# A change to a kernel

A Trainium2 kernel in raw Bass. Each change is traced through the code before it is run; then its result is given, and at the end why.

## The inputs

The reference program's inputs, by name, type and shape:

~~~text
x: float32 [6250, 64]
src: int32 [206250]
dst: int32 [206250]
edge_type_65: int32 [206250]
L0_gnn_W: float32 [2, 65, 64, 64]
L0_gnn_root: float32 [2, 64, 64]
L0_gnn_bias: float32 [2, 64]
L0_gnn_res_W: float32 [2, 64, 64]
L0_gnn_res_b: float32 [2, 64]
L1_gnn_W1: float32 [64, 64]
L1_gnn_b1: float32 [64]
L1_gnn_W2: float32 [64, 64]
L1_gnn_b2: float32 [64]
L1_gnn_gamma: float32 [64]
L1_gnn_beta: float32 [64]
L2_gnn_W1: float32 [64, 128]
L2_gnn_as1: float32 [2, 64]
L2_gnn_ad1: float32 [2, 64]
L2_gnn_b1: float32 [128]
L2_gnn_W2: float32 [128, 128]
L2_gnn_as2: float32 [2, 64]
L2_gnn_ad2: float32 [2, 64]
L2_gnn_b2: float32 [64]
L3_gnn_W1_l: float32 [64, 128]
L3_gnn_b1: float32 [128]
L3_gnn_W1_r: float32 [64, 128]
L3_gnn_W2_l: float32 [128, 64]
L3_gnn_b2: float32 [64]
L3_gnn_W2_r: float32 [128, 64]
~~~

## The kernel

This version passes the check below. Parts that the changes do not touch are left out, as marked.

~~~python
import struct
import concourse.bass as bass
from concourse import mybir
from contextlib import ExitStack, contextmanager
P = 128
N = 6250
E = 206250
D = 64
R = 65
NB = -(-N // P)
LAST = N - (NB - 1) * P
PADNODE = NB * P
# ... lines 13 to 15 left out
UNIT = 2
GRP = 8
GU = GRP // UNIT
PAIRS = -(-(-(-EC // UNIT) + KEYS) // (2 * GU))
# ... lines 20 to 41 left out
def later(i):
    return not (isinstance(i, int) and i == 0)
def rounds(eng, n, body):
    body(0)
    with eng.Fori(1, n) as i:
        body(i)
class Order:
    def __init__(self, eng, sem, base=0):
        self.eng, self.sem, self.base, self.n = eng, sem, base, 0
# ... lines 51 to 54 left out
class Chip:
    def __init__(self, nc, ctx):
        self.nc, self.ctx = nc, ctx
        self.stages = 0
        self.block = self.buffers = None
        self.quad = ctx.enter_context(nc.psum_tensor("quad", [P, 2048], fp32))
        self.bank = [self.quad[:, i * 512:(i + 1) * 512] for i in range(4)]
        self.bank += [ctx.enter_context(nc.psum_tensor(f"bank{i}", [P, 512], fp32)) for i in range(4, 8)]
# ... lines 63 to 130 left out
        self.block = c.keep(f"{name}_block", [1, LISTS], i32)
# ... lines 132 to 139 left out
class Network:
# ... lines 141 to 156 left out
            def _(dve):
                v.memset(keyv[:, ETAIL:EC], PADNODE).then_inc(filled, 1)
                v.memset(othv[:, ETAIL:EC], PADNODE - 2).then_inc(filled, 1)
                v.memset(relv[:, ETAIL:EC], R).then_inc(filled, 1)
                v.memset(ping[0][:, EC + UNIT * NB:COLS], TAILWORD).then_inc(filled, 1)
            @block.sync
            def _(sp):
                sp.wait_ge(filled, len(self.sources) + 1)
                for dst_sb, src_dram in self.sources:
                    sp.dma_start(dst_sb[0:P - 1, :],
                                 src_dram[0:(P - 1) * EC].rearrange("(p c) -> p c", c=EC)).then_inc(loaded, 16)
                    sp.dma_start(dst_sb[P - 1:P, 0:ETAIL],
                                 src_dram[(P - 1) * EC:E].rearrange("(p c) -> p c", p=1)).then_inc(loaded, 16)
    def run(self, ping, words, tmp):
# ... lines 171 to 174 left out
        with c.scope() as sb:
# ... lines 176 to 186 left out
            with c.stage(name, "step", "totalled", "summed", "sorted", "turned", "lifted",
# ... lines 188 to 191 left out
                def _(pool):
                    nc.gpsimd.iota(chunkno[:, :], pattern=[[1, GROUPS]], base=0, channel_multiplier=GROUPS,
                                   allow_small_or_imprecise_dtypes=True).then_inc(numbered, 1)
# ... lines 195 to 208 left out
                def _(dve):
# ... lines 210 to 242 left out
                    done, lift, cur = [0, 0], [0, 0], [0, 0]
# ... lines 244 to 248 left out
                    def stage(halves, bit):
                        nonlocal n
                        lo, hi = HALF * halves[0], HALF * (halves[-1] + 1)
# ... lines 252 to 273 left out
                    def turn(k, h, back):
                        lift[h], cur[h] = turn_of(k, h, back), cur[h] ^ 1
# ... lines 276 to 325 left out
                    last = f1.rearrange("p (g e) -> p g e", e=P)[:, :, P - 1]
# ... lines 327 to 332 left out
                    dve.wait_ge(lifted, turn_of(TOP, 1, False))
# ... lines 334 to 345 left out
                def _(pe):
                    pe.wait_ge(totalled, NB)
                    nc.tensor.matmul(overall, c.ones[:, :], total[:, :], start=True, stop=True).then_inc(summed, 1)
                    def turn(h, at, buffer):
                        pe.wait_ge(sort, at)
                        for g in range(h * GROUPS // 2, (h + 1) * GROUPS // 2):
                            last = nc.tensor.transpose(quad[:, g * P:(g + 1) * P], ping[buffer][:, g * P:(g + 1) * P],
                                                       c.ident[:, :])
                        last.then_inc(turned, 1)
# ... lines 355 to 362 left out
                def _(act):
                    def lift(k, h, back):
                        act.wait_ge(turned, turn_of(k, h, back))
                        lo, hi = h * HALF, (h + 1) * HALF
                        src = quad[:, lo:hi]
                        if back:
                            to = ping[phase_buffer(k) ^ ((k - 7) % 2) ^ 1][:, lo:hi]
                            nc.scalar.activation(to, src, ACT.Copy).then_inc(lifted, 1)
                        elif k == TOP:
                            to = words[:, :].rearrange("p (a g) -> p g a", g=GROUPS)
                            nc.scalar.activation(to[:, h * GROUPS // 2:(h + 1) * GROUPS // 2, :],
                                                 src.rearrange("p (g a) -> p g a", a=P), ACT.Copy).then_inc(lifted, 1)
                        else:
# ... lines 376 to 380 left out
                            nc.scalar.activation(d[:, :, same_sign, :], s[:, :, same_sign, :], ACT.Copy)
                            nc.scalar.activation(d[:, :, other_sign, :], s[:, :, other_sign, :], ACT.Copy,
                                                 scale=-1.0).then_inc(lifted, 1)
                    for h in range(2):
                        lift(FREE, h, False)
                    for k in range(FREE + 1, TOP + 1):
                        for h in range(2):
                            lift(k, h, True)
                        for h in range(2):
                            lift(k, h, False)
def unit_blocks(nc, which, row, g):
    return nc.values_load_multi_w_load_instructions(row[0:1, bass.ds(g * GU, GU)], engines=(which,), min_val=0,
# ... lines 393 to 397 left out
def pipeline(eng, step, drain=None):
    def both(i):
        step(i, 0, i, 1)
        step(i, 1, i + 1, 0)
    rounds(eng, PAIRS - 1, both)
    step(PAIRS - 1, 0, PAIRS - 1, 1)
    step(PAIRS - 1, 1, None, None)
    if drain:
        drain(PAIRS - 1, 1)
def two_ahead(eng, step):
# ... lines 408 to 410 left out
    rounds(eng, PAIRS - 1, both)
    step(PAIRS - 1, 0, None)
    step(PAIRS - 1, 1, None)
def before(i, h):
    return (i, 0) if h else (i - 1, 1)
def gather_groups(nc, pool, table, idx, ib, G, gathered, free, copied, started):
# ... lines 417 to 432 left out
    def two(j):
        one(j * 2, not later(j), 0, True)
        one(j * 2 + 1, False, 1, True)
    bring(0, 0)
    rounds(pool, PAIRS // 2, two)
    one(PAIRS - 1, False, 0, False)
    for h in range(2):
        pool.wait_ge(gathered[h], 16 * GRP * PAIRS)
def edge_pass(c, name, table, idx, edges, acc, adj):
    nc = c.nc
    width = table.shape[-1]
    with (c.scope() as sb,
          c.stage(name, "gathered0", "gathered1", "used0", "used1", "copied", "started", "marked0", "marked1",
                  "weighed0", "weighed1", "added") as (
                      block, gathered0, gathered1, used0, used1, copied, started, marked0, marked1,
                      weighed0, weighed1, added)):
        gathered, used, marked, weighed = (gathered0, gathered1), (used0, used1), (marked0, marked1), (weighed0, weighed1)
        G = sb(f"{name}_G", [P, 2, GRP, width], fp32)
        onehot = sb(f"{name}_onehot", [P, 2, GRP, P], fp32)
        ib = sb(f"{name}_ib", [P, 2, 2 * GRP], i32)
        rows = sb(f"{name}_rows", [P, 2, GRP, width], fp32)
        base = adj.start
        @block.gpsimd
        def _(pool):
            gather_groups(nc, pool, table, idx, ib, G, gathered,
                          [[(weighed[h], 1)] for h in range(2)], copied, started)
        @block.vector
        def _(dve):
            def mark(i, h):
                if later(i):
                    dve.wait_ge(used[h], i)
                nc.vector.tensor_tensor(onehot[:, h, :, :], same(c.iota, GRP),
                                        per_chunk(edges.local, i * (2 * GRP) + h * GRP, P),
                                        ALU.is_equal).then_inc(marked[h], 1)
            def weigh(i, h):
                dve.wait_ge(gathered[h], i * (16 * GRP) + 16 * GRP)
                nc.vector.tensor_tensor(rows[:, h, :, :], G[:, h, :, :],
                                        per_chunk(edges.weight, i * (2 * GRP) + h * GRP, width),
                                        ALU.mult).then_inc(weighed[h], 1)
            def add(i, h):
                b = unit_blocks(nc, dve.engine, edges.block, i * 2 + h)
                dve.wait_ge(used[h], i + 1)
                o = Order(dve, added, i * (2 * GU) + h * GU)
                for u in range(GU):
                    at = acc[:, bass.ds(b[u], 1), :]
# ... lines 478 to 510 stand in the diff
                for h in range(2):
                    adj.lift(act, i * 2 + (base + h), h, not later(i))
            rounds(act, PAIRS, lift)
        @block.sync
        def _(sp):
            def send(i):
                for h in range(2):
                    adj.send(sp, i * 2 + (base + h), h, not later(i))
            rounds(sp, PAIRS, send)
SLOTS_A = 33 * P
SQ = SLOTS_A // P
BATCH = 8
ROWD = NB * P
assert CH + TILES + 1 <= SLOTS_A
class Adjacency:
    def __init__(self, c, sb, sorted_words, chunk_ends, sd, ds):
        self.c, self.words, self.ends, self.sd, self.ds = c, sorted_words, chunk_ends, sd, ds
        self.src = sb("adj_src", [P, SLOTS_A], bf16)
        self.dst = sb("adj_dst", [P, SLOTS_A], bf16)
        self.keep = sb("adj_keep", [P, SLOTS_A], fp32)
        self.at = sb("adj_at", [1, SLOTS_A], i32)
        self.iotab = sb("adj_iota", [P, P], bf16)
    def prepare(self, counts, places):
        c, nc, v = self.c, self.c.nc, self.c.nc.vector
        with (nc.sbuf_tensor("slot_ends", [P, CH], fp32) as ends,
              nc.sbuf_tensor("slot_under", [P, CH], fp32) as under,
              nc.sbuf_tensor("slot_no", [P, SQ], fp32) as no,
              nc.sbuf_tensor("slot_turn", [P, SQ], i32) as turn,
              nc.sbuf_tensor("slot_count", [P, SQ], fp32) as count,
              nc.sbuf_tensor("slot_next", [P, SQ], fp32) as after,
              nc.sbuf_tensor("slot_counti", [P, SQ], i32) as counti,
              nc.sbuf_tensor("slot_f", [P, 6, SQ], fp32) as f,
              nc.sbuf_tensor("slot_i", [P, SQ], i32) as i,
              nc.sbuf_tensor("slot_rows", [P, SQ, 2, P], fp32) as rows,
              nc.sbuf_tensor("slot_running", [P, SLOTS_A], fp32) as running,
              c.stage("slots", "numbered", "ended", "step", "countout", "countin", "gathered", "based", "turned",
                      "lifted", "placeout", "placein") as (
                          block, numbered, ended, step, countout, countin, gathered, based, turned, lifted,
                          placeout, placein)):
            @block.gpsimd
            def _(pool):
                nc.gpsimd.iota(no[:, :], pattern=[[1, SQ]], base=0, channel_multiplier=SQ,
                               allow_small_or_imprecise_dtypes=True).then_inc(numbered, 1)
                nc.gpsimd.iota(turn[:, :], pattern=[[1, SQ]], base=0, channel_multiplier=SQ).then_inc(numbered, 1)
                pool.wait_ge(countout, 1)
                for q in range(SQ):
                    nc.gpsimd.indirect_dma_start(rows[:, q, :, :].rearrange("p t e -> p (t e)"), None, self.words,
# ... lines 558 to 577 left out
            def _(dve):
# ... lines 579 to 586 left out
                tile, strip, low, sign, code, base = (f[:, n, :] for n in range(6))
                o.link(v.tensor_tensor(tile, no[:, :], count[:, :], ALU.subtract))
                o.link(v.tensor_scalar(base, tile, float(P), None, ALU.mult))
# ... lines 590 to 597 left out
                o.link(v.tensor_scalar(turn[:, :], turn[:, :], 31, None, ALU.bitwise_and))
                o.link(v.tensor_scalar(code, turn[:, :], float(NB * ROWD), None, ALU.add))
# ... lines 600 to 610 left out
                v.tensor_tensor(rows[:, :, 0, :], rows[:, :, 0, :],
                                base.rearrange("p (q a) -> p q a", a=1).to_broadcast([P, SQ, P]),
                                ALU.subtract).then_inc(based, 1)
                dve.wait_ge(lifted, SQ)
            @block.tensor
            def _(pe):
                pe.wait_ge(based, 1)
                for q in range(SQ):
                    if q >= 2:
                        pe.wait_ge(lifted, q - 1)
                    for t in range(2):
                        last = nc.tensor.transpose(c.bank[q % 2][:, t * P:(t + 1) * P], rows[:, q, t, :], c.ident[:, :])
                    last.then_inc(turned, 1)
            @block.scalar
            def _(act):
                for q in range(SQ):
                    act.wait_ge(turned, q + 1)
                    for t, out in enumerate((self.src, self.dst)):
                        last = nc.scalar.activation(out[:, :].rearrange("p (s q) -> p q s", q=SQ)[:, q, :],
                                                    c.bank[q % 2][:, t * P:(t + 1) * P], ACT.Copy)
                    last.then_inc(lifted, 1)
    def begin(self, sb):
# ... lines 633 to 636 left out
        self.marked, self.made, self.joined, self.turned, self.lifted, self.started = (
            c.nc.alloc_semaphore(f"adj_{s}") for s in ("marked", "made", "joined", "turned", "lifted", "started"))
        self.sems = [self.marked, self.made, self.joined, self.turned, self.lifted, self.started]
        self.start = self.end = 0
        self.sent = self.tsent = None
    def phase(self, name, batches):
# ... lines 643 to 646 left out
        self.sent = [c.nc.alloc_semaphore(f"adj_{name}_sent{h}") for h in range(2)]
        self.tsent = [c.nc.alloc_semaphore(f"adj_{name}_tsent{h}") for h in range(2)]
        self.sems += self.sent + self.tsent
    def finish(self):
        self.c.clear(self.sems)
    def landed(self, eng, now, earlier, a, h, first):
        if not first:
            eng.wait_ge(now[h], (a - h - self.start) * (8 * BATCH))
        elif self.start:
            eng.wait_ge(earlier[h], self.earlier_total)
# ... lines 657 to 665 left out
    def mark(self, dve, a, h, first):
        c, v = self.c, self.c.nc.vector
        if not (first and self.start == 0):
            dve.wait_ge(self.made, a - 1)
        for t, values in enumerate((self.src, self.dst)):
            last = v.tensor_tensor(self.marks[:, h, t, :, :], same(self.iotab, BATCH),
                                   values[:, self.batch(a)].rearrange("p (k a) -> p k a", a=1).to_broadcast([P, BATCH, P]),
                                   ALU.is_equal)
        last.then_inc(self.marked, 1)
    def join(self, dve, a, h, first):
# ... lines 676 to 686 left out
    def products(self, pe, a, h, first):
        c, nc = self.c, self.c.nc
        pe.wait_ge(self.marked, a + 1)
        pe.wait_ge(self.joined, a * BATCH + BATCH)
        for k in range(BATCH):
            last = nc.tensor.matmul(c.bank[k // 4][:, (k % 4) * P:(k % 4 + 1) * P], self.marks[:, h, 0, k, :],
                                    self.marks[:, h, 1, k, :], start=True, stop=True)
        last.then_inc(self.made, 1)
    def turn(self, pe, a, h, first):
        c, nc = self.c, self.c.nc
        pe.wait_ge(self.joined, a * BATCH + 2 * BATCH)
        if not (first and self.start == 0 and h == 0):
            pe.wait_ge(self.lifted, a * 2)
        for k in range(BATCH):
            last = nc.tensor.transpose(c.bank[2 + k // 4][:, (k % 4) * P:(k % 4 + 1) * P], self.tile[:, h, k, :],
                                       c.ident[:, :])
        last.then_inc(self.turned, 1)
    def lift(self, act, a, h, first):
# ... lines 705 to 724 left out
STRIPS = ((0, 28), (28, NB))
def dense_pass(c, name, rows_of, src, acc, hollow=False):
    nc = c.nc
    wide = max(hi - lo for lo, hi in STRIPS)
    with (c.scope() as sb,
# ... lines 730 to 732 left out
        rows = sb(f"{name}_rows", [P, 3, wide, P], fp32)
        sums = sb(f"{name}_sums", [D, NB * P], fp32)
        steps = [(w, k) for w in range(len(STRIPS)) for k in range(NB)]
        def banks(w):
            lo, hi = STRIPS[w]
            return [(m, lo + 4 * m, min(hi, lo + 4 * m + 4)) for m in range(-(-(hi - lo) // 4))]
        @block.sync
        def _(sp):
            for n, (w, k) in enumerate(steps):
                lo, hi = STRIPS[w]
                if n >= 3:
                    sp.wait_ge(used, n - 2)
                sp.dma_start(rows[:, n % 3, 0:hi - lo, :], rows_of(k, lo, hi)).then_inc(loaded[n % 3], 16)
        @block.vector
        def _(dve):
            if hollow:
                done = 0
                for n, (w, k) in enumerate(steps):
                    lo, hi = STRIPS[w]
# ... lines 752 to 759 left out
        def _(act):
            n = 0
            for w, (lo, hi) in enumerate(STRIPS):
                act.wait_ge(used, NB * (w + 1))
                for m, b0, b1 in banks(w):
                    nc.scalar.activation(sums[:, b0 * P:b1 * P], c.bank[m][0:D, 0:(b1 - b0) * P], ACT.Copy
                                         ).then_inc(lifted, 1)
        @block.tensor
        def _(pe):
            hollows = 0
            for n, (w, k) in enumerate(steps):
                lo, hi = STRIPS[w]
# ... lines 772 to 777 left out
                for m, b0, b1 in banks(w):
                    last = nc.tensor.matmul(c.bank[m][0:D, 0:(b1 - b0) * P], src[:, k, :],
# ... lines 780 to 787 left out
def relation_weights(c, edges, counts):
    nc = c.nc
    HB = GRP // 2
    with c.scope() as sb:
        onehot = sb("cw_onehot", [P, 2, GRP, P], bf16)
# ... lines 793 to 801 left out
        with c.stage("count", "used0", "used1", "marked0", "marked1", "added", "cleared") as (
                block, used0, used1, marked0, marked1, added, cleared):
            used, marked = (used0, used1), (marked0, marked1)
            @block.vector
            def _(dve):
                nc.vector.memset(counts[:, :, :], 0.0).then_inc(cleared, 1)
                dve.wait_ge(cleared, 1)
                def mark(i, h):
                    if later(i):
                        dve.wait_ge(used[h], i)
                    mark_node(i, h)
                    mark_relation(i, h).then_inc(marked[h], 1)
# ... lines 814 to 821 left out
                def step(i, h, ni, nh):
                    if ni is not None:
                        mark(ni, nh)
                    add(i, h)
# ... lines 826 to 828 left out
            def _(pe):
                def products(i):
                    for h in range(2):
# ... lines 832 to 834 left out
                        for k in range(GRP):
                            u = k // UNIT
                            last = nc.tensor.matmul(c.bank[h][:, u * R:(u + 1) * R], onehot[:, h, k, :],
# ... lines 838 to 841 left out
        with c.stage("weigh", "marked0", "marked1", "turned0", "turned1", "spread0", "spread1", "looked0",
                     "looked1", "picked") as (block, marked0, marked1, turned0, turned1, spread0, spread1,
                                              looked0, looked1, pick):
            marked, turned, spread, looked = (marked0, marked1), (turned0, turned1), (spread0, spread1), (looked0, looked1)
            @block.vector
            def _(dve):
                def mark(i, h):
                    if later(i):
                        dve.wait_ge(turned[h], i)
                    mark_node(i, h).then_inc(marked[h], 1)
# ... lines 852 to 861 left out
                def step(i, h, ni):
                    if ni is not None:
                        mark(ni, h)
                    choose(i, h)
                    if ni is not None:
                        mark_relation(ni, h)
# ... lines 868 to 875 left out
            def _(act):
                def spread_out(i):
                    for h in range(2):
                        act.wait_ge(turned[h], i + 1)
                        if later(i):
                            act.wait_ge(looked[h], i)
                        nc.scalar.activation(onehotT[:, h, :, :].rearrange("p k n -> p (k n)"),
                                             c.bank[6 + h][:, :].bitcast(bf16), ACT.Copy).then_inc(spread[h], 1)
                rounds(act, PAIRS, spread_out)
            @block.tensor
            def _(pe):
                def turn(i, h):
                    pe.wait_ge(marked[h], i + 1)
                    if later(i):
                        pe.wait_ge(spread[h], i)
                    for k in range(GRP):
                        last = nc.tensor.transpose(c.bank[6 + h][:, :].bitcast(bf16)[:, k * P:(k + 1) * P],
                                                   onehot[:, h, k, :], c.identb[:, :])
                    last.then_inc(turned[h], 1)
                def look(i, h):
# ... lines 896 to 899 left out
                    for k in range(GRP):
                        at = (k % HB) * R
                        last = nc.tensor.matmul(c.bank[2 + 2 * h + k // HB][:, at:at + R], onehotT[:, h, k, :],
                                                counts[:, bass.ds(b[k // UNIT], 1), :].rearrange("p a r -> p (a r)"),
                                                start=True, stop=True)
                    last.then_inc(looked[h], 1)
                def step(i, h, ni):
                    look(i, h)
                    if ni is not None:
                        turn(ni, h)
# ... lines 910 to 912 left out
                pe.wait_ge(pick, PAIRS * 6)
def block_rounds(eng, one):
# ... lines 915 to 917 left out
    rounds(eng, NB // 2, both)
    if NB % 2:
        one(NB // 2, 0)
def node_product(c, name, src, weight, out):
    nc = c.nc
    K, M = src.shape[-1], weight.shape[-1]
    with (nc.sbuf_tensor(f"{name}_x", [P, 2, P], fp32) as xb,
          nc.sbuf_tensor(f"{name}_xT", [K, 2, P], fp32) as xT,
# ... lines 926 to 928 left out
        taken, turned, lifted = (taken0, taken1), (turned0, turned1), (lifted0, lifted1)
        made, stored = (made0, made1), (out0, out1)
        @block.gpsimd
        def _(pool):
            nc.gpsimd.memset(xb[:, :, :], 0.0).then_inc(blanked, 1)
        @block.scalar
        def _(act):
            def take(i, h):
                if later(i):
                    act.wait_ge(turned[h], i)
                nc.scalar.activation(xb[:, h, 0:K], src[:, bass.ds(i * 2 + h, 1), :].rearrange("p a k -> p (a k)"),
                                     ACT.Copy).then_inc(taken[h], 1)
            act.wait_ge(blanked, 1)
            block_rounds(act, take)
        @block.vector
        def _(dve):
            def lift(i, h):
                dve.wait_ge(turned[h], i + 1)
                if later(i):
                    dve.wait_ge(made[h], i)
                nc.vector.tensor_copy(xT[:, h, :], c.bank[h][0:K, 0:P]).then_inc(lifted[h], 1)
            def store(i, h):
                dve.wait_ge(made[h], i + 1)
                nc.vector.tensor_copy(out[:, bass.ds(i * 2 + h, 1), :],
                                      c.bank[2 + h][:, 0:M].rearrange("p (a m) -> p a m", a=1)).then_inc(stored[h], 1)
            def one(i, h):
                lift(i, h)
                if later(i) or h:
# ... lines 957 to 960 left out
        def _(pe):
            def turn(i, h):
                pe.wait_ge(taken[h], i + 1)
                if later(i):
                    pe.wait_ge(lifted[h], i)
                nc.tensor.transpose(c.bank[h][:, 0:P], xb[:, h, :], c.ident[:, :]).then_inc(turned[h], 1)
            def product(i, h):
                pe.wait_ge(lifted[h], i + 1)
                if later(i):
                    pe.wait_ge(stored[h], i)
                nc.tensor.matmul(c.bank[2 + h][:, 0:M], xT[:, h, :], weight, start=True, stop=True).then_inc(made[h], 1)
            def one(i, h):
                turn(i, h)
                if later(i) or h:
# ... lines 975 to 977 left out
PIECES = 10
PW = R * D // PIECES
assert PW * PIECES == R * D and PW <= 512
PAIRED = KEYS // 2
TRING = 3
class RelationTable:
    def __init__(self, c, name, src, weight, table, sb):
        self.c, self.name, self.src, self.weight, self.table = c, name, src, weight, table
        self.xT = sb(f"{name}_xT", [P, 2, P], fp32)
        self.w = sb(f"{name}_w", [P, R * D], fp32)
        self.y = sb(f"{name}_y", [P, 2, R * D], fp32)
        with c.stage(name, "weights", "turned", "lifted", "made", "moved", "sent0", "sent1") as (block, *sems):
            self.sems = sems
    def blocks(self, pair):
        return [2 * pair + h for h in range(2) if 2 * pair + h < NB]
    def run(self, lo, hi, adj=None):
        c, nc = self.c, self.c.nc
        weights, turned, lifted, made, moved, sent0, sent1 = self.sems
        sent, xT, y = (sent0, sent1), self.xT, self.y
        def bank(n):
            return c.bank[5 + n % TRING][:, 0:PW]
        def turned_into(pair):
            return c.bank[4][:, (pair % 2) * P:(pair % 2 + 1) * P]
        with c.stage(f"{self.name}run") as (block,):
            @block.sync
            def _(sp):
                if lo == 0:
                    for h in range(2):
                        sp.dma_start(self.w[h * D:(h + 1) * D, :].rearrange("d (r k) -> d r k", k=D),
                                     self.weight.rearrange("r d k -> d r k")).then_inc(weights, 16)
                for pair in range(lo, hi):
                    for b in self.blocks(pair):
                        if adj:
                            adj.send(sp, adj.start + 2 * b, 0, b == 0)
                        sp.wait_ge(moved, (b + 1) * PIECES)
                        sp.dma_start(self.table[b * P:(b + 1) * P, :], y[:, b % 2, :]).then_inc(sent[b % 2], 16)
                        if adj:
                            adj.send(sp, adj.start + 2 * b + 1, 1, b == 0)
# ... lines 1016 to 1041 stand in the diff
                    if pair >= 2:
                        pe.wait_ge(lifted, pair - 1)
                    nc.tensor.transpose(turned_into(pair), self.src[:, 2 * pair:2 * pair + 2, :].rearrange("p b d -> p (b d)"),
# ... lines 1045 to 1050 stand in the diff
                        h = b % 2
                        if h == 0:
                            pe.wait_ge(lifted, pair + 1)
                        if h == 1 and pair + 1 < hi:
                            turn(pair + 1)
                        for j in range(PIECES):
                            n = b * PIECES + j
                            if n >= TRING:
                                pe.wait_ge(moved, n - TRING + 1)
# ... lines 1060 to 1075 stand in the diff
        def _(dve):
            o = Order(dve, stepped)
            work(c.nc.vector, o.link)
def load(c, name, *pairs):
    with c.stage(name, "moved") as (block, moved):
        @block.sync
        def _(sp):
            for dst, src in pairs:
                sp.dma_start(dst, src).then_inc(moved, 16)
            sp.wait_ge(moved, 16 * len(pairs))
def over(vec, n):
    return vec.rearrange("p (a w) -> p a w", a=1).to_broadcast([P, n, vec.shape[-1]])
def inner(col, w):
    return col.rearrange("p (n a) -> p n a", a=1).to_broadcast([P, col.shape[-1], w])
def layer_norm(c, name, x, h, eps=1e-5):
    nc = c.nc
    with (nc.sbuf_tensor(f"{name}_sq", [P, NB, D], fp32) as sq,
          nc.sbuf_tensor(f"{name}_sum", [P, NB], fp32) as total,
          nc.sbuf_tensor(f"{name}_mean", [P, NB], fp32) as mean,
          nc.sbuf_tensor(f"{name}_sd", [P, NB], fp32) as sd,
          c.stage(name, "step", "var", "root") as (block, stepped, var, root)):
        @block.vector
        def _(dve):
            v = nc.vector
            o = Order(dve, stepped)
            X = x[:, 0:NB, :]
            o.link(v.tensor_tensor(X, X, h, ALU.add))
            o.link(v.tensor_reduce(total[:, :], X, AX.X, ALU.add))
            o.link(v.tensor_scalar(mean[:, :], total[:, :], 1.0 / D, None, ALU.mult))
            o.link(v.tensor_tensor(X, X, inner(mean[:, :], D), ALU.subtract))
            o.link(v.tensor_tensor(sq[:, :, :], X, X, ALU.mult))
            o.link(v.tensor_reduce(total[:, :], sq[:, :, :], AX.X, ALU.add))
            v.tensor_scalar(total[:, :], total[:, :], 1.0 / D, float(eps), ALU.mult, ALU.add).then_inc(var, 1)
            dve.wait_ge(root, 1)
            o.link(v.reciprocal(sd[:, :], sd[:, :]))
            o.link(v.tensor_tensor(X, X, inner(sd[:, :], D), ALU.mult))
        @block.scalar
        def _(act):
            act.wait_ge(var, 1)
            nc.scalar.activation(sd[:, :], total[:, :], ACT.Sqrt).then_inc(root, 1)
def gat_max(c, name, table, edges, best, asrc, spill, room):
    nc = c.nc
    G2 = 2 * GRP
    with (c.scope() as sb,
# ... lines 1120 to 1124 left out
        gathered, marked, spilled = (gathered0, gathered1), (marked0, marked1), (spilled0, spilled1)
        shifted, turned = (shifted0, shifted1), (turned0, turned1)
# ... lines 1127 to 1129 left out
        alpha = room.rearrange("p b w -> p (b w)")[:, 0:4 * GRP * P].rearrange(
            "p (h u d k n) -> p h u d k n", h=2, u=GU, d=2, k=UNIT)
        top = sb(f"{name}_top", [P, 2, GU, 2], fp32)
        @block.gpsimd
        def _(pool):
            gather_groups(nc, pool, table, edges.node, ib, G, gathered,
                          [[(shifted[h], 1), (kept[h], 1), (spilled[h], 16)] for h in range(2)], copied, started)
        @block.sync
        def _(sp):
            def out(i):
                for h in range(2):
                    sp.wait_ge(gathered[h], i * (16 * GRP) + 16 * GRP)
                    sp.dma_start(spill[bass.ds(i * 2 + h, 1), :, :].rearrange("a p w -> p (a w)"),
                                 G[:, h, :, :].rearrange("p k w -> p (k w)")).then_inc(spilled[h], 16)
            rounds(sp, PAIRS, out)
            for h in range(2):
                sp.wait_ge(spilled[h], 16 * PAIRS)
        @block.vector
        def _(dve):
            def mark(i, h):
                if later(i):
                    dve.wait_ge(shifted[h], i)
                nc.vector.tensor_tensor(other[:, h, :, :], same(c.iota, GRP), per_chunk(edges.local, i * G2 + h * GRP, P),
                                        ALU.not_equal).then_inc(marked[h], 1)
            def reduce(i, h):
                b = unit_blocks(nc, dve.engine, edges.block, i * 2 + h)
                dve.wait_ge(turned[h], i + 1)
                o = Order(dve, maxed, i * (2 * (GU + 1)) + h * (GU + 1))
                for u in range(GU):
                    last = nc.vector.tensor_reduce(top[:, h, u, :], c.bank[4 * h + u][:, :].rearrange(
                        "p (d e) -> p d e", d=2), AX.X, ALU.max)
                o.link(last)
                for u in range(GU):
                    at = best[:, bass.ds(b[u], 1), :]
                    o.link(nc.vector.tensor_tensor(at, at, top[:, h, u:u + 1, :], ALU.max))
            def step(i, h, ni, nh):
                if ni is not None:
                    mark(ni, nh)
                dve.wait_ge(gathered[h], i * (16 * GRP) + 16 * GRP)
                nc.vector.tensor_copy(asrc[:, bass.ds(i * G2 + h * GRP, GRP), :],
                                      G[:, h, :, 2 * HW:GW]).then_inc(kept[h], 1)
                reduce(i, h)
            mark(0, 0)
            pipeline(dve, step)
        @block.scalar
        def _(act):
            def shift(i):
                for h in range(2):
                    act.wait_ge(marked[h], i + 1)
                    act.wait_ge(gathered[h], i * (16 * GRP) + 16 * GRP)
                    if later(i):
                        act.wait_ge(turned[h], i)
                    for k in range(GRP):
                        for d in range(2):
                            last = nc.scalar.activation(alpha[:, h, k // UNIT, d, k % UNIT, :], other[:, h, k, :],
                                                        ACT.Identity, scale=NEG,
                                                        bias=G[:, h, k, 2 * HW + d:2 * HW + d + 1])
                    last.then_inc(shifted[h], 1)
            rounds(act, PAIRS, shift)
        @block.tensor
        def _(pe):
            def turn(i):
                for h in range(2):
                    pe.wait_ge(shifted[h], i + 1)
                    if later(i):
                        pe.wait_ge(maxed, i * (2 * (GU + 1)) - (GU + 1) * (2 - h) + 1)
                    for u in range(GU):
                        for d in range(2):
                            for k in range(UNIT):
                                at = (d * UNIT + k) * P
                                last = nc.tensor.transpose(c.bank[4 * h + u][:, at:at + P], alpha[:, h, u, d, k, :],
                                                           c.ident[:, :])
                    last.then_inc(turned[h], 1)
            rounds(pe, PAIRS, turn)
def gat_pass(c, name, spill, edges, asrc, node, acc, room):
# ... lines 1205 to 1207 left out
    with c.scope() as sb, c.stage(name, *names, "added", "logits") as (block, *sems):
        loaded, used, marked, turned, spread, looked, ready, exped, weighed, lifted = (
            tuple(sems[2 * n:2 * n + 2]) for n in range(10))
        added, logits = sems[20:]
        room = room.rearrange("p b w -> p (b w)")
        rows, weighted, marks = 2 * GRP * GW, 4 * GRP * HW, 2 * GRP * P
# ... lines 1214 to 1216 left out
        onehot = sb(f"{name}_onehot", [P, 2, GRP, P], bf16)
# ... lines 1218 to 1228 left out
        def _(sp):
            def bring(i):
                for h in range(2):
                    if later(i):
                        sp.wait_ge(weighed[h], i)
# ... lines 1234 to 1238 left out
        def _(dve):
            def mark(i, h):
                if later(i):
                    dve.wait_ge(turned[h], i)
                    dve.wait_ge(lifted[h], i)
                nc.vector.tensor_tensor(onehot[:, h, :, :], same(c.iota, GRP),
                                        per_chunk(edges.local, i * (2 * GRP) + h * GRP, P),
                                        ALU.is_equal).then_inc(marked[h], 1)
# ... lines 1247 to 1258 left out
            def weigh(i, h):
# ... lines 1260 to 1268 left out
            def blocks(i, h):
                return unit_blocks(nc, dve.engine, edges.block, i * 2 + h)
# ... lines 1271 to 1291 left out
        def _(act):
# ... lines 1293 to 1298 left out
            def weigh(i, h):
                act.wait_ge(ready[h], i + 1)
                if later(i):
                    act.wait_ge(weighed[h], i)
                nc.scalar.activation(e[:, h, :, :], logit[:, h, :, :], ACT.Exp).then_inc(exped[h], 1)
            def lift(i, h):
                act.wait_ge(marked[h], i + 1)
                if later(i):
                    act.wait_ge(used[h], i)
                nc.scalar.activation(onehot32[:, h, :, :], onehot[:, h, :, :], ACT.Copy).then_inc(lifted[h], 1)
            def step(i, h, ni, nh):
                weigh(i, h)
                if ni is not None:
                    spread_out(ni, nh)
                lift(i, h)
# ... lines 1314 to 1316 left out
        def _(pe):
            def turn(i, h):
                pe.wait_ge(marked[h], i + 1)
                if later(i):
                    pe.wait_ge(spread[h], i)
                for k in range(GRP):
                    last = nc.tensor.transpose(turnbank(h)[:, k * P:(k + 1) * P], onehot[:, h, k, :], c.identb[:, :])
                last.then_inc(turned[h], 1)
            def look(i, h):
# ... lines 1326 to 1329 left out
                for k in range(GRP):
                    last = nc.tensor.matmul(nodeof[h][:, k, :], onehotT[:, h, k, :],
# ... lines 1332 to 1334 left out
            def total(i, h):
# ... lines 1336 to 1339 left out
                for k in range(GRP):
                    last = nc.tensor.matmul(sums(h, k // UNIT), onehot32[:, h, k, :], x[:, h, k, :],
                                            start=k % UNIT == 0, stop=k % UNIT == UNIT - 1)
                last.then_inc(used[h], 1)
            def step(i, h, ni, nh):
                look(i, h)
                if ni is not None:
                    turn(ni, nh)
                if later(i) or h:
                    total(*before(i, h))
# ... lines 1350 to 1353 left out
def rgcn(c, x, edges, W, root, bias, res_W, res_b, ytab, out, adj):
    nc = c.nc
    h = x
    for l in range(2):
# ... lines 1358 to 1361 left out
        with (nc.sbuf_tensor(f"rg_acc{l}", [P, KEYS, D], fp32) as acc,):
# ... lines 1363 to 1365 left out
            with (nc.sbuf_tensor(f"rg_w{l}", [D, 2 * D], fp32) as w,
                  nc.sbuf_tensor(f"rg_b{l}", [P, 2 * D], fp32) as b,
                  nc.sbuf_tensor(f"rg_t{l}", [P, NB, 2 * D], fp32) as t):
# ... lines 1369 to 1379 left out
def gin(c, x, rows_of, W1, b1, W2, b2, gamma, beta, out, eps=1e-5):
    nc = c.nc
    with (nc.sbuf_tensor("gi_acc", [P, KEYS, D], fp32) as acc,
          nc.sbuf_tensor("gi_w", [D, 2 * D], fp32) as w,
          nc.sbuf_tensor("gi_v", [P, 4, D], fp32) as vec,
          nc.sbuf_tensor("gi_m", [P, 4, D], fp32) as m,
          nc.sbuf_tensor("gi_sq", [P, NB, D], fp32) as sq):
# ... lines 1387 to 1421 left out
            def _(pe):
                for n in range(2):
                    pe.wait_ge(part, n + 1)
                    nc.tensor.matmul(c.bank[n][:, 0:D], c.ones[:, :], m[:, 2 * n, :], start=True,
                                     stop=True).then_inc(whole, 1)
            @block.scalar
            def _(act):
                act.wait_ge(var, 1)
                nc.scalar.activation(m[:, 0, :], m[:, 3, :], ACT.Sqrt).then_inc(sqrt, 1)
def gat_layer(c, name, src, W, a_s, a_d, edges, gtab, spill, acc):
    nc = c.nc
    with (nc.sbuf_tensor(f"{name}_node", [P, KEYS, 4], fp32) as node,
          nc.sbuf_tensor(f"{name}_parts", [P, KEYS, 12], bf16) as parts,
          nc.sbuf_tensor(f"{name}_alpha", [P, NB, 4], fp32) as alpha,
# ... lines 1436 to 1486 left out
            def _(act):
                act.wait_ge(ready, 1)
                nc.scalar.activation(self_e[:, :, :], self_l[:, :, :], ACT.Exp).then_inc(exped, 1)
# ... lines 1490 to 1610 left out
                def _(sp):
                    adj.all_sent(sp)
# ... lines 1613 to 1646 left out
~~~

## The check

Each version is built for the chip and then run in the instruction-level simulator with its race detector on. The run must end, and the outputs must be finite and agree with the reference within bounds. A version can fail by a data race, a semaphore race, a deadlock, NaN or inf, wrong values, a read of memory that it has not written, or a refusal by the build. The simulator fills memory that was never written with NaN and refuses most reads of bytes that still belong to an earlier tile.

## Change 1, to the kernel above

~~~diff
--- before.py
+++ after.py
@@ -478,33 +478,35 @@
                     o.link(nc.vector.tensor_tensor(at, at, c.bank[4 + h][:, u * width:(u + 1) * width].rearrange(
                         "p (a w) -> p a w", a=1), ALU.add))
             def step(i, h, ni, nh):
+                weigh(i, h)
+                adj.join(dve, i * 2 + (base + h), h, not later(i))
                 if ni is not None:
+                    adj.mark(dve, i * 2 + (base + h + 1), nh, not later(i) and h == 0)
                     mark(ni, nh)
                 if later(i) or h:
                     add(*before(i, h))
-                weigh(i, h)
-                adj.mark(dve, i * 2 + (base + h), h, not later(i))
-                adj.join(dve, i * 2 + (base + h), h, not later(i))
             if base == 0:
                 adj.clear_first(dve)
             mark(0, 0)
+            adj.mark(dve, base, 0, True)
             pipeline(dve, step, add)
         @block.tensor
         def _(pe):
-            def products(i):
-                for h in range(2):
-                    pe.wait_ge(marked[h], i + 1)
-                    pe.wait_ge(weighed[h], i + 1)
-                    if later(i):
-                        pe.wait_ge(added, i * (2 * GU) - GU + h * GU)
-                    for k in range(GRP):
-                        u = k // UNIT
-                        last = nc.tensor.matmul(c.bank[4 + h][:, u * width:(u + 1) * width], onehot[:, h, k, :],
-                                                rows[:, h, k, :], start=k % UNIT == 0, stop=k % UNIT == UNIT - 1)
-                    last.then_inc(used[h], 1)
-                    adj.products(pe, i * 2 + (base + h), h, not later(i))
-                    adj.turn(pe, i * 2 + (base + h), h, not later(i))
-            rounds(pe, PAIRS, products)
+            def step(i, h, ni, nh):
+                pe.wait_ge(marked[h], i + 1)
+                pe.wait_ge(weighed[h], i + 1)
+                if later(i):
+                    pe.wait_ge(added, i * (2 * GU) - GU + h * GU)
+                for k in range(GRP):
+                    u = k // UNIT
+                    last = nc.tensor.matmul(c.bank[4 + h][:, u * width:(u + 1) * width], onehot[:, h, k, :],
+                                            rows[:, h, k, :], start=k % UNIT == 0, stop=k % UNIT == UNIT - 1)
+                last.then_inc(used[h], 1)
+                adj.turn(pe, i * 2 + (base + h), h, not later(i))
+                if ni is not None:
+                    adj.products(pe, i * 2 + (base + h + 1), nh, False)
+            adj.products(pe, base, 0, True)
+            pipeline(pe, step)
         @block.scalar
         def _(act):
             def lift(i):
@@ -1016,26 +1018,28 @@
                 if hi == PAIRED:
                     sp.wait_ge(sent[0], 16 * (NB // 2 + NB % 2))
                     sp.wait_ge(sent[1], 16 * (NB // 2))
-            @block.scalar
-            def _(act):
-                def lift(pair):
-                    act.wait_ge(turned, pair + 1)
-                    if pair >= 2:
-                        act.wait_ge(made, (pair - 1) * 2 * PIECES)
-                    nc.scalar.activation(xT[:, pair % 2, :], turned_into(pair), ACT.Copy).then_inc(lifted, 1)
-                lift(lo)
-                for pair in range(lo, hi):
-                    for b in self.blocks(pair):
-                        for j in range(PIECES):
-                            n = b * PIECES + j
-                            act.wait_ge(made, n + 1)
-                            if j == 0 and b >= 2:
-                                act.wait_ge(sent[b % 2], 16 * (b // 2))
-                            nc.scalar.activation(y[:, b % 2, j * PW:(j + 1) * PW], bank(n), ACT.Copy).then_inc(moved, 1)
-                            if j == 1 and b % 2 == 1 and pair + 1 < hi:
-                                lift(pair + 1)
-                            if adj and j % 5 == 4:
-                                adj.lift(act, adj.start + 2 * b + j // 5, j // 5, b == 0)
+            def lift(eng, copy, pair):
+                eng.wait_ge(turned, pair + 1)
+                if pair >= 2:
+                    eng.wait_ge(made, (pair - 1) * 2 * PIECES)
+                copy(xT[:, pair % 2, :], turned_into(pair)).then_inc(lifted, 1)
+            def evict(eng, copy, b, j):
+                eng.wait_ge(made, b * PIECES + j + 1)
+                if j == 0 and b >= 2:
+                    eng.wait_ge(sent[b % 2], 16 * (b // 2))
+                copy(y[:, b % 2, j * PW:(j + 1) * PW], bank(b * PIECES + j)).then_inc(moved, 1)
+            if adj is None:
+                @block.scalar
+                def _(act):
+                    def copy(out, data):
+                        return nc.scalar.activation(out, data, ACT.Copy)
+                    lift(act, copy, lo)
+                    for pair in range(lo, hi):
+                        for b in self.blocks(pair):
+                            for j in range(PIECES):
+                                evict(act, copy, b, j)
+                                if j == 1 and b % 2 == 1 and pair + 1 < hi:
+                                    lift(act, copy, pair + 1)
             @block.tensor
             def _(pe):
                 def turn(pair):
@@ -1045,6 +1049,8 @@
                                         c.ident[:, :]).then_inc(turned, 1)
                 if lo == 0:
                     pe.wait_ge(weights, 32)
+                if adj:
+                    adj.products(pe, adj.start, 0, True)
                 turn(lo)
                 for pair in range(lo, hi):
                     for b in self.blocks(pair):
@@ -1060,16 +1066,30 @@
                             nc.tensor.matmul(bank(n), xT[h * D:(h + 1) * D, pair % 2, :],
                                              self.w[h * D:(h + 1) * D, j * PW:(j + 1) * PW],
                                              start=True, stop=True).then_inc(made, 1)
-                            if adj and j % 5 == 4:
-                                adj.products(pe, adj.start + 2 * b + j // 5, j // 5, b == 0)
-                                adj.turn(pe, adj.start + 2 * b + j // 5, j // 5, b == 0)
+                            if adj and j % 5 == 2:
+                                a = 2 * b + j // 5
+                                adj.turn(pe, adj.start + a, a % 2, b == 0)
+                                if a + 1 < 2 * NB:
+                                    adj.products(pe, adj.start + a + 1, 1 - a % 2, False)
             if adj:
+                @block.scalar
+                def _(act):
+                    for a in range(2 * NB):
+                        adj.lift(act, adj.start + a, a % 2, a < 2)
                 @block.vector
                 def _(dve):
+                    lift(dve, nc.vector.tensor_copy, lo)
+                    adj.mark(dve, adj.start, 0, True)
                     for b in range(NB):
                         for h in range(2):
-                            adj.mark(dve, adj.start + 2 * b + h, h, b == 0)
-                            adj.join(dve, adj.start + 2 * b + h, h, b == 0)
+                            a = 2 * b + h
+                            adj.join(dve, adj.start + a, h, b == 0)
+                            if a + 1 < 2 * NB:
+                                adj.mark(dve, adj.start + a + 1, 1 - h, a < 1)
+                            for j in range(5 * h, 5 * h + 5):
+                                evict(dve, nc.vector.tensor_copy, b, j)
+                                if j == 1 and b % 2 == 1 and b // 2 + 1 < hi:
+                                    lift(dve, nc.vector.tensor_copy, b // 2 + 1)
 def vector_steps(c, name, work):
     with c.stage(name, "step") as (block, stepped):
         @block.vector
~~~

### Trace

1. Hunks in order.
 - `edge_pass` vector: `step` now runs `weigh`, `adj.join(a)`, `adj.mark(a+1)`, `mark`, `add`; a prologue `adj.mark(dve, base, 0, True)` is added. Touches `marks`, `tile`, `onehot`, `rows`, banks 0, 1, 4, 5 and `marked`, `made`, `joined`, `used`, `weighed`.
 - `edge_pass` tensor: `rounds(..., products)` becomes `pipeline(pe, step)`, with `adj.products(base)` first, then per step edge matmuls, `adj.turn(a)`, `adj.products(a+1)`.
 - `RelationTable.run` scalar: `lift` and `evict` become shared functions. With `adj` None the scalar engine runs them as before.
 - `run` tensor: with `adj`, `adj.products(pe, adj.start, 0, True)` before `turn(lo)`. Inside, at j = 2 and j = 7, `adj.turn(a)` then `adj.products(a+1)`.
 - `run` with `adj`: the scalar engine does only `adj.lift`. The vector engine takes over `lift` and `evict`, beside its `adj.mark` and `adj.join`. Touches bank 4, banks 5 to 7, `xT`, `y`, `turned`, `lifted`, `made`, `moved`, `sent`.

2. Edge pass, first trips with base 0. Vector: `adj.clear_first`, `mark(0,0)`, `adj.mark(0)`, then `step(0,0)`: `weigh(0,0)`, `join(0)`, `adj.mark(1)`, `mark(0,1)`. Tensor: `adj.products(0)` waits `self.marked >= 1` and `self.joined >= 8`; the body of `clear_first` is left out, but the same threshold of 8 stood for batch 0 before. Next come the edge matmuls, `adj.turn(0)` with `joined >= 16`, and `adj.products(1)` with `marked >= 2`. `adj.mark(1)` has first True and start 0, so it does not wait, and slot 1 of `marks` is unread then. No cycle is seen here.

3. Can slot reuse of `marks` race? `adj.mark(2)` is called at i = 0, h = 1 with first False and waits `made >= 1`, the completion of `products(0)`, the last reader of slot 0. At a general a+1 the wait is `made >= a`, so `products(a-1)` in the same slot has finished. This closes on `dve.wait_ge(self.made, a - 1)`.

4. Can `products(a+1)` overwrite banks 0 and 1 before `join(a)` has read them? It waits `joined >= (a+1)*8 + 8`, the same value as `turn(a)`, namely all 8 parts of join a. Closed by `pe.wait_ge(self.joined, a * BATCH + BATCH)`.

5. `weigh(i,h)` moved to the front of its step: can it overwrite `rows[:, h]` while the tensor engine reads it? For (1,0), `mark(1,0)` in the preceding vector step (0,1) has already passed `dve.wait_ge(used[0], 1)`. The vector sequence keeps that wait in front of the write, so it closes.

6. Do the edge waits form a cycle at a middle trip? Tensor step (1,0) waits `added >= 8 - 4 = 4`, with GU = 4, so it needs `add(0,0)`. The vector engine issues that in step (0,1), after `join(1)` and `adj.mark(2)`. `join(1)` naturally takes `products(1)`, issued at the end of tensor step (0,0); its own wait lines are left out. Step (1,1) waits `added >= 8`, which `add(0,1)` of vector step (1,0) provides; `join(2)` before it depends on `products(2)` at the end of tensor step (0,1). The last step has `ni` None, so no extra product or mark is made, and the batches number 1 + (2*PAIRS - 1) = 2*PAIRS. The printed waits hold together.

7. Operands of the table's new owner: `tensor_copy` from fp32 PSUM to fp32 SBUF on VectorE. The Trainium skill's PSUM page allows VectorE to read PSUM. PW = 416 fp32, so a ring bank holds it. Legal.

8. Table steady state, block b. Tensor at j = 2: matmul n = 10b+2 needs `moved >= 10b`, all earlier blocks. `adj.turn(2b)` needs `join(2b)` and `products(2b+1)` needs `mark(2b+1)`; the vector engine issues both before the evictions of block b. At j = 7, `moved >= 10b+5` is met by evictions 0 to 4, which come before `join(2b+1)`. `products(2b+1)` was issued at j = 2, so this join can proceed. The last batch is 97, and `a + 1 < 2 * NB` stops the next product and mark. The steady loop closes.

9. Bank 4: could `turn(pair+1)` write while VectorE reads the other half? At h = 0 the tensor engine has waited `lifted >= pair + 1`, so the copy of `pair` is over before `turn(pair + 1)` at h = 1. Closed.

10. Table prologue with `adj`. Tensor order: `pe.wait_ge(weights, 32)` when lo is 0, then `adj.products(pe, adj.start, 0, True)`, then `turn(lo)`. Vector order: `lift(dve, nc.vector.tensor_copy, lo)`, then `adj.mark(dve, adj.start, 0, True)`. Does either side get through?
 - With lo = 0 the vector `lift` begins `eng.wait_ge(turned, pair + 1)`, i.e. `turned >= 1`. Its only increment is the transpose in `turn(0)`, after `adj.products` on the tensor engine.
 - `adj.products` begins `pe.wait_ge(self.marked, a + 1)` with a = `adj.start`. Each `adj.mark` increments `marked` once; batches before the start give `marked = adj.start`. The missing increment is `adj.mark(dve, adj.start, ...)`, behind the vector `lift`.
 So tensor waits for vector's second item, and vector waits for tensor's third item.

11. Could something else break that cycle? Earlier edge passes make exactly their own batches (step 6), so no surplus mark exists. `turned` is this table's own semaphore, and an earlier run could only have raised it to its own `hi`, whereas the wait asks for the transpose of pair `lo` of this run. The scalar engine now issues only `adj.lift`, which touches neither. The printed sync waits also supply neither. Each engine has its own instruction stream in the Trainium skill's architecture overview, and a wait at the head of the stream holds what follows it. The cycle stands on every schedule.

12. Does the run with `adj` occur? Its call in `rgcn` is left out, but `rgcn` takes `adj`, and the branch and its `adj.send` lines exist for that. The vector loop over all NB blocks means it covers the whole table.

13. Weighing: the edge-pass reordering closes on its `made`, `joined` and `used` waits, and the table's steady loop is consistent. The table's prologue does not start: `lift(lo)` on the vector engine needs `turn(lo)`, which stands behind `adj.products`, which needs the `adj.mark` behind `lift(lo)`. No race or wrong value in the printed lines comes before it. The forecast is a deadlock at the first table run that carries the adjacency work.

Verdict before the run: it deadlocks (chance of passing: 4 in 100).

### Result

The version deadlocked.

~~~text
DeadlockException: Deadlock detected!
simulate(): machine quiescent with 8 timeline(s) still parked — deadlock:
  Core 0: PE waits for DVE, DVE waits for PE.
  The program has branches, so an instruction said to be still to come may never run.
  Core 0: PE is stuck at I-17917 (EventSemaphore, just before kernel.py:694): adj_marked (Sem100) is 214 and must be >= 215. DVE I-30930 (TensorTensor, kernel.py:673) would add 1, but comes 2 instructions after I-30927, where DVE is stuck; 103 more instructions would add to it.
  Core 0: DVE is stuck at I-30927 (TensorCopy, kernel.py:1025): rtable118_turned (Sem115) is 0 and must be >= 1. PE I-17926 (Matmult, kernel.py:1048) would add 1, but comes 9 instructions after I-17917, where PE is stuck; 24 more instructions would add to it.
  Core 0: PL is stuck at I-34195 (EventSemaphore, just before kernel.py:75): barrier_Pool_Activation_PE_DVE_SP_gather (Sem96) is 0 and must be >= 4. ACT I-34186 (Drain, just after kernel.py:716) would add 1, but comes 3529 instructions after I-20929, where ACT is stuck; 395 more instructions would add to it.
  Core 0: ACT is stuck at I-20929 (EventSemaphore, just before kernel.py:711): adj_turned (Sem103) is 214 and must be >= 215. PE I-17940 (Matmult, kernel.py:703) would add 1, but comes 21 instructions after I-17917, where PE is stuck; 103 more instructions would add to it.
  ... the rest is left out
~~~

## Trying a fix

Step 10 found this: PE lacks `adj_marked` 215 (at 214), DVE lacks `rtable118_turned` 1 (at 0). A repair must break one prologue wait. Issuing `turn(lo)` before `adj.products` does so: for `lo` 0 it awaits only the weights. The edge prologue has no such pair.

~~~diff
--- before.py
+++ after.py
@@ -1050,7 +1050,7 @@
                 if lo == 0:
                     pe.wait_ge(weights, 32)
+                turn(lo)
                 if adj:
                     adj.products(pe, adj.start, 0, True)
-                turn(lo)
                 for pair in range(lo, hi):
                     for b in self.blocks(pair):
~~~

The transpose of pair 0 now precedes the wait on `marked`, so the vector `lift` passes and `adj.mark` supplies 215 for `adj.products`. Bank 4 and banks 0 and 1 stay disjoint, and no count changes. The steady loop closes on its printed waits, through the last batch. The remaining risk is a left-out wait in `adj.join`, `adj.lift` or `adj.send` that meets the new engine orders, or a fault the deadlock hid; it looks small. Chance of passing: 90 in 100.

The patched version passed the check.

The pass confirms that the reordered prologue starts and that the run ends; it was not run on a chip. The patch cures the fault: it adds no wait, and the first `adj.products` merely queues behind one transpose. "A repair must break one prologue wait" is false: both waits stay, and only the cycle through them is broken. By the code, issuing `adj.mark` ahead of the vector `lift` would also do.

## Why change 1 failed

Two in-order engines hang when each waits for an increment that stands behind the other's wait. The rule comes from the code and the message.

Before the change the table's `lift` ran on the scalar engine, so no lift stood ahead of `adj.mark` on the vector engine, and the tensor engine issued `turn(lo)` before any `adj.products`. A chip would likely hang too (not run): the Trainium skill's hang page names unsatisfiable semaphore waits as a cause.

The trace in hindsight. The forecast was right, and by the right cause. Step 10 decided it, and the message bears out its symbolic count and its case of `lo` = 0.

Recounted: the thresholds 4 and 8 of step 6, 10b and 10b+5 of step 8, the 416 of step 7 and the last batch 97 of step 8 all hold.

Step 12 rested on the left-out call in `rgcn`. The message settles that a run with `adj` occurs, for the vector engine waits there in a TensorCopy on the table's own semaphore, and only the branch with `adj` issues that lift on the vector engine. Steps 2, 4, 6 and 8 leaned on left-out bodies of `clear_first` and `join`; the pass of the patched version shows that they do not stop the simulator. Nothing here settles them for a chip.

To carry over. When work is moved from one engine to another, write out each engine's stream in order with its waits, prologues included, and check that the increment each wait needs does not stand behind another engine's wait that closes a loop.
